# A change to a kernel

A Trainium2 kernel in raw Bass. Each change is traced through the code before it is run; then its result is given, and at the end why.

## The kernel

This version passes the check below. Parts that the changes do not touch are left out, as marked.

~~~python
import concourse.bass as bass
from concourse import mybir
from contextlib import ExitStack
HI, LO = 0, 1
TERMS = ((HI, HI), (HI, LO), (LO, HI))
def xattn_ffn(nc, x, ctx, wq, wk, wv, wo, ffn_w, ffn_b, gate_w, in_cs, out_cs, out):
    fp32 = mybir.dt.float32
    f32r = mybir.dt.float32r
    ALU = mybir.AluOpType
    ACT = mybir.ActivationFunctionType
    AX = mybir.AxisListType
    P = 128
    B, T, D = x.shape
    HC = D // P
    HEADS = wq.shape[1] // P
    G = wk.shape[1] // P
    QH = 4
    QUADS = HEADS // G // QH
    KEYS = 2 * T
    KC = KEYS // P
    E = gate_w.shape[0]
    HALF = 4
    NHALF = B // HALF
    UNITS = NHALF * QH
    PRE_UNITS = 2 * B + 2 * G * NHALF
    SCALE = float(P) ** -0.5
    EPS = 1e-5
    OS = 4
    es = ExitStack()
    with es:
        def sb(stack, name, shape, dt=fp32):
            return stack.enter_context(nc.sbuf_tensor(name, shape, dt))
        def sem(name):
            return es.enter_context(nc.semaphore(name))
        k_park = nc.dram_tensor("k_park", (G, P, B, 2, KEYS), fp32).ap()
        v_park = nc.dram_tensor("v_park", (G, P, B, 2, KC, P), fp32).ap()
        xT = sb(es, "xT", [P, 2, HC, B * T], f32r)
        acc = sb(es, "acc", [P, B, D])
# ... lines 39 to 66 left out
        with ExitStack() as att:
# ... lines 68 to 72 left out
            pT = sb(att, "pT", [P, 2, KC, QH, T], f32r)
            oT = sb(att, "oT", [P, 2, QH, T], f32r)
            yT = sb(att, "yT", [P, 2, HC, T])
            oscale = sb(att, "oscale", [P, OS, D])
            gmax = sb(att, "gmax", [P, 1])
            gexp = sb(att, "gexp", [P, E])
            gsum = sb(att, "gsum", [P, 1])
            grec = sb(att, "grec", [P, 1])
            route3 = sb(att, "route3", [P, P])
            routeT = sb(att, "routeT", [P, T], f32r)
        sgnT = wq_pair[:, HI]
        z_buf = raw_b[:, 0:2]
        z_pair = wq_pair[:, LO].rearrange("p (n s) (c t) -> p n s c t", n=2, c=HC)
        bank = [es.enter_context(nc.psum_tensor(f"bank{i}", [P, 512], fp32)) for i in range(8)]
        s_bank, t_bank, proj_bank = bank[0:2], bank[2:4], bank[6:8]
        av_bank, wo_bank = bank[4], bank[5]
        router_bank = [proj_bank[0]] * (B - 2) + t_bank
        oscale_bank = [proj_bank[1]] * (B - 1) + [proj_bank[0]]
        prod_bank = [proj_bank[1]] * (B - 4) + s_bank + [av_bank, wo_bank]
        x_in = [sem(f"x_in{b}") for b in range(B)]
        c_in = [sem(f"c_in{b}") for b in range(B)]
        wv_in = [sem(f"wv_in{c}") for c in range(HC)]
        wk_in, wq_in, wo_in, gate_in, bias_in, scales_in, ffn_in = (
            sem(n) for n in ("wk_in", "wq_in", "wo_in", "gate_in", "bias_in", "scales_in", "ffn_in"))
        k_in = [sem(f"k_in{b}") for b in range(B)]
        v_in = [sem(f"v_in{b}") for b in range(B)]
        v_parked = [sem(f"v_parked{i}") for i in range(2)]
        k_parked = [sem(f"k_parked{i}") for i in range(2)]
        out_stored = sem("out_stored")
        zeroed, const_ready = sem("zeroed"), sem("const_ready")
        scales_hi, scales_ready, route3_zeroed = (
            sem("scales_hi"), sem("scales_ready"), sem("route3_zeroed"))
        wv_hi, wv_lo, wk_hi, wk_lo, wq_hi, wq_lo, wo_hi, wo_lo = (
            sem(n) for n in ("wv_hi", "wv_lo", "wk_hi", "wk_lo", "wq_hi", "wq_lo", "wo_hi", "wo_lo"))
        stats_ready, mv_ready, rstd_ready, rstd_step, y_ready = (
            sem(n) for n in ("stats_ready", "mv_ready", "rstd_ready", "rstd_step", "y_ready"))
        xt_ready, xt_hi, xt_lo, ct_ready, ct_hi, ct_lo = (
            sem(n) for n in ("xt_ready", "xt_hi", "xt_lo", "ct_ready", "ct_hi", "ct_lo"))
        proj_ready, proj_hi, proj_lo = sem("proj_ready"), sem("proj_hi"), sem("proj_lo")
        s_ready, max_ready, exp_ready, rsum_ready, prob_ready, pt_ready, pt_hi, pt_lo = (
            [sem(f"{n}{p}") for p in range(2)]
            for n in ("s_ready", "max_ready", "exp_ready", "rsum_ready", "prob_ready", "pt_ready",
                      "pt_hi", "pt_lo"))
        av_ready, o_hi, o_lo, wo_ready, acc_ready = (
            sem(n) for n in ("av_ready", "o_hi", "o_lo", "wo_ready", "acc_ready"))
        sgn_step, sgn_ready, sgnt_ready, sgnt_copied, gatet_ready, gatet_copied = (
            sem(n) for n in ("sgn_step", "sgn_ready", "sgnt_ready", "sgnt_copied", "gatet_ready",
                             "gatet_copied"))
        yt_ready, yt_copied, logit_ready, gmax_ready, gexp_ready, grec_ready, route_ready = (
            sem(n) for n in ("yt_ready", "yt_copied", "logit_ready", "gmax_ready", "gexp_ready",
                             "grec_ready", "route_ready"))
        routet_ready, routet_copied, iscale_ready, oscale_ready, oscale_copied = (
            sem(n) for n in ("routet_ready", "routet_copied", "iscale_ready", "oscale_ready",
                             "oscale_copied"))
        route_hi = sem("route_hi")
        z_ready, z_hi, z_lo, ffn_ready, scaled_ready, bias_added, out_ready, last_out_ready = (
            sem(n) for n in ("z_ready", "z_hi", "z_lo", "ffn_ready", "scaled_ready", "bias_added",
                             "out_ready", "last_out_ready"))
        block = es.enter_context(nc.Block())
        def count(g, per_quad, qd, k):
            return g * (QUADS * per_quad) + (per_quad * qd + k)
        def following(g, qd):
            return (g, qd + 1) if qd + 1 < QUADS else (g + 1, 0)
        def steps(g, qd, k):
            return g * (QUADS * B) + (B * qd + k + 1)
        def open_loop(engine, *semaphores):
            for s in semaphores:
                engine.sem_inc(s, 1)
        @block.sync
        def _(sp):
            wq_v = wq.rearrange("(c p) n -> p c n", p=P)
            wo_v = wo.rearrange("(h p) n -> p h n", p=P)
            def words(pair):
                return pair.bitcast(fp32)
            def load_x(b):
                sp.dma_start(acc[:, b, :], x[b]).then_inc(x_in[b], 16)
            def load_c(b):
                sp.dma_start(craw[:, b, :], ctx[b]).then_inc(c_in[b], 16)
            def load_wq(g, quad):
                cols = bass.ds(g * (QUADS * QH * P) + quad * QH * P, QH * P)
                sp.dma_start(raw_a[:, :, :], wq_v[:, :, cols]).then_inc(wq_in, 16)
            def load_wo(g, quad):
                heads = bass.ds(g * (QUADS * QH) + quad * QH, QH)
                sp.dma_start(raw_b[:, :, :], wo_v[:, heads, :]).then_inc(wo_in, 16)
            def load_kv(g, b):
                sp.dma_start(words(kg[:, b, :, :]), k_park[bass.ds(g, 1), :, b, :, :].rearrange(
                    "a p s k -> p (a s) k")).then_inc(k_in[b], 16)
                sp.dma_start(words(vg[:, b, :, :, :]), v_park[bass.ds(g, 1), :, b, :, :, :].rearrange(
                    "a p s c k -> p (a s) c k")).then_inc(v_in[b], 16)
# ... lines 162 to 189 left out
            for u in range(G * NHALF):
                g, half = divmod(u, NHALF)
                sp.wait_ge(proj_lo, 2 * B + 2 * u + 2)
                sp.dma_start(k_park[g, :, half * HALF:(half + 1) * HALF].rearrange(
                    "p b s k -> p (b s k)"), words(k_stage[:, u % 2]).rearrange("p b s c k -> p (b s c k)")
                    ).then_inc(k_parked[u % 2], 16)
# ... lines 196 to 201 left out
            def group(g, last):
                for qd in range(QUADS):
                    if last and qd == QUADS - 1:
                        sp.wait_ge(wq_lo, count(g, HC, qd, HC))
                        sp.dma_start(raw_a[:, :, :], ffn_w.rearrange("(c p) n -> p c n", p=P)
                                     ).then_inc(ffn_in, 16)
                        break
                    sp.wait_ge(wq_lo, count(g, HC, qd, HC))
                    load_wq(g, qd + 1)
                    sp.wait_ge(wo_lo, count(g, QH, qd, QH))
                    load_wo(g, qd + 1)
                if not last:
                    qd = QUADS - 1
                    for b in range(B):
                        for p in range(2):
                            sp.wait_ge(s_ready[p], steps(g, qd, b + 1))
                        sp.wait_ge(av_ready, steps(g, qd, b + 1))
                        load_kv(g + 1, b)
            with sp.Fori(0, G - 1) as g:
                group(g, False)
            group(G - 1, True)
            for b in range(B):
                if b < B - 1:
                    sp.wait_ge(out_ready, b + 1)
                else:
                    sp.wait_ge(last_out_ready, 1)
                sp.dma_start(out[b], acc[:, b, :]).then_inc(out_stored, 16)
            sp.wait_ge(out_stored, 16 * B)
        @block.gpsimd
        def _(pool):
            open_loop(pool, *prob_ready)
            pool.memset(ident[:, :], 0.0).then_inc(zeroed, 1)
            pool.memset(neg_half[:, :], -0.5).then_inc(const_ready, 1)
            pool.memset(scales[:, :, :].bitcast(fp32), 0.0).then_inc(zeroed, 1)
            pool.wait_ge(zeroed, 1)
            pool.affine_select(out=ident[:, :], in_=ident[:, :], compare_op=ALU.not_equal, fill=1.0,
                               base=0, pattern=[[-1, P]], channel_multiplier=1
                               ).then_inc(const_ready, 1)
            def split_lo(pair, raw, c, hi_sem, hi_count, lo_sem):
                pool.wait_ge(hi_sem, hi_count)
                nc.gpsimd.tensor_tensor(pair[:, LO, c, :], raw[:, c, :], pair[:, HI, c, :],
                                        ALU.subtract).then_inc(lo_sem, 1)
            def make_rstd(i):
                step = 4 * i
                col = slice(i, i + 1)
                pool.wait_ge(mv_ready, i + 1)
                nc.gpsimd.tensor_scalar(vare[:, col], mv[:, i, 1:2], EPS, None, ALU.add
                                        ).then_inc(rstd_step, 1)
                pool.wait_ge(rstd_step, step + 1)
                nc.gpsimd.tensor_tensor(rstd0[:, col], vare[:, col], neg_half[:, :], ALU.pow
                                        ).then_inc(rstd_step, 1)
                pool.wait_ge(rstd_step, step + 2)
                nc.gpsimd.tensor_tensor(nwt[:, col], rstd0[:, col], rstd0[:, col], ALU.mult
                                        ).then_inc(rstd_step, 1)
                pool.wait_ge(rstd_step, step + 3)
                nc.gpsimd.tensor_tensor(nwt2[:, col], nwt[:, col], vare[:, col], ALU.mult
                                        ).then_inc(rstd_step, 1)
                pool.wait_ge(rstd_step, step + 4)
                nc.gpsimd.tensor_scalar(nwt3[:, col], nwt2[:, col], -0.5, 1.5, ALU.mult, ALU.add
                                        ).then_inc(rstd_ready, 1)
                pool.wait_ge(rstd_ready, 2 * i + 1)
                nc.gpsimd.tensor_tensor(rstd[:, col], rstd0[:, col], nwt3[:, col], ALU.mult
                                        ).then_inc(rstd_ready, 1)
            pool.wait_ge(const_ready, 2)
# ... lines 266 to 271 left out
            def normalise(g, qd, t, p):
                pool.wait_ge(exp_ready[p], steps(g, qd, t + 1))
                pool.wait_ge(rsum_ready[p], steps(g, qd, t + 1))
                nc.gpsimd.tensor_tensor(prob[:, p], prob[:, p],
                                        rsum[:, p].unsqueeze(2).to_broadcast([P, 2, KEYS]),
                                        ALU.mult).then_inc(prob_ready[p], 1)
            def bias_add(b):
                pool.wait_ge(y_ready, B + b + 1)
                nc.gpsimd.tensor_tensor(acc[:, b], acc[:, b], bias_b[:, :], ALU.add
                                        ).then_inc(bias_added, 1)
            def ffn_add(b):
                pool.wait_ge(scaled_ready, b + 1)
                pool.wait_ge(bias_added, b + 1)
                nc.gpsimd.tensor_tensor(acc[:, b], acc[:, b], oscale[:, b % OS], ALU.add
                                        ).then_inc(out_ready, 1)
            def step(g, qd, t):
                if t + 1 < B:
                    for p in range(2):
                        normalise(g, qd, t + 1, p)
                if 1 <= t <= HC:
                    split_lo(wq_pair, raw_a, t - 1, wq_hi, count(g, HC, qd, HC + t), wq_lo)
            def last_quad_step(t):
                g, qd = G - 1, QUADS - 1
                if t + 1 < B:
                    normalise(g, qd, t + 1, 0)
                if t >= 2:
                    bias_add(t - 2)
                if t + 1 < B:
                    normalise(g, qd, t + 1, 1)
                if t >= 1:
                    make_rstd(B + t - 1)
                if 3 <= t < B - 1:
                    ffn_add(t - 3)
            def group(g, last):
                for qd in range(QUADS):
                    for h in range(QH):
                        split_lo(wo_pair, raw_b, h, wo_hi, count(g, QH, qd, h + 1), wo_lo)
                    for p in range(2):
                        normalise(g, qd, 0, p)
                    for t in range(B):
                        if last and qd == QUADS - 1:
                            last_quad_step(t)
                        else:
                            step(g, qd, t)
# ... lines 316 to 326 left out
        def _(act):
            open_loop(act, *exp_ready, *pt_hi, o_hi)
            def copy(dst, src):
                return nc.scalar.activation(dst, src, ACT.Copy)
            def split_hi(pair, raw, c, sem_):
                copy(pair[:, HI, c, :], raw[:, c, :]).then_inc(sem_, 1)
            def xt_half(b):
                act.wait_ge(xt_ready, b + 1)
                copy(xT[:, HI, :, b * T:(b + 1) * T],
                     t_bank[0][:, :].rearrange("p (c t) -> p c t", c=HC)).then_inc(xt_hi, 1)
            def ct_half(b):
                act.wait_ge(ct_ready, b + 1)
                copy(cT[:, HI, :, b * T:(b + 1) * T],
                     t_bank[1][:, :].rearrange("p (c t) -> p c t", c=HC)).then_inc(ct_hi, 1)
# ... lines 341 to 384 left out
            def q_half(g, qd, u):
                half, h = divmod(u, QH)
                act.wait_ge(proj_ready, count(g, UNITS, qd, PRE_UNITS + u + 1))
                act.wait_ge(s_ready[h // 2], steps(g, qd, 0))
                nc.scalar.activation(qT[:, HI, h, half * 512:(half + 1) * 512],
                                     proj_bank[u % 2][:, :], ACT.Copy, scale=SCALE
                                     ).then_inc(proj_hi, 1)
            def exps(g, qd, t, p):
                act.wait_ge(max_ready[p], steps(g, qd, t + 1))
                act.wait_ge(pt_ready[p], steps(g, qd, t))
                for j in range(2):
                    ins = nc.scalar.activation(prob[:, p, j], s_bank[p][:, j * KEYS:(j + 1) * KEYS],
                                               ACT.Exp, bias=nmax[:, p, j:j + 1],
                                               accum_out=esum[:, p, j:j + 1])
                ins.then_inc(exp_ready[p], 1)
            def pt_half(g, qd, t, p):
                act.wait_ge(pt_ready[p], steps(g, qd, t + 1))
                act.wait_ge(av_ready, steps(g, qd, t))
                copy(pT[:, HI, :, 2 * p:2 * p + 2, :],
                     t_bank[p][:, :].rearrange("p (c h t) -> p c h t", c=KC, h=2)
                     ).then_inc(pt_hi[p], 1)
            def o_half(g, qd, t):
                act.wait_ge(av_ready, steps(g, qd, t + 1))
                act.wait_ge(wo_ready, steps(g, qd, t))
                copy(oT[:, HI].rearrange("p h t -> p (h t)"), av_bank[:, :]).then_inc(o_hi, 1)
            def sgn_copy(c):
                act.wait_ge(sgnt_ready, c + 1)
                copy(sgnT[:, c, :], proj_bank[c % 2][:, :]).then_inc(sgnt_copied, 1)
            def routet_copy(b):
                act.wait_ge(routet_ready, b + 1)
                act.wait_ge(oscale_ready, b)
                copy(routeT[:, :], router_bank[b][:, 0:T]).then_inc(routet_copied, 1)
            def oscale_copy(b):
                act.wait_ge(oscale_ready, b + 1)
                if b >= OS:
                    act.wait_ge(out_ready, b - OS + 1)
                copy(oscale[:, b % OS], oscale_bank[b][:, :]).then_inc(oscale_copied, 1)
            def z_half(b):
                act.wait_ge(z_ready, b + 1)
                if b >= 2:
                    act.wait_ge(ffn_ready, b - 1)
                copy(z_pair[:, b % 2, HI], z_buf[:, b % 2].rearrange("p (c t) -> p c t", c=HC)
                     ).then_inc(z_hi, 1)
            def yt_copy(b):
                act.wait_ge(yt_ready, b + 1)
                if b >= 2:
                    act.wait_ge(z_ready, b - 1)
                    act.wait_ge(logit_ready, b - 1)
                copy(yT[:, b % 2], router_bank[b][:, :].rearrange("p (c t) -> p c t", c=HC)
                     ).then_inc(yt_copied, 1)
            def gate_exp(b):
                act.wait_ge(gmax_ready, b + 1)
                nc.scalar.activation(gexp[:, :], router_bank[b][:, 0:E], ACT.Exp, bias=gmax[:, :],
                                     accum_out=gsum[:, :]).then_inc(gexp_ready, 1)
            def step(g, qd, t):
                pt_half(g, qd, t, 0)
                if t + 1 < B:
                    exps(g, qd, t + 1, 0)
                pt_half(g, qd, t, 1)
                if t + 1 < B:
                    exps(g, qd, t + 1, 1)
                if t == 0:
                    q_half(g, qd, UNITS - 1)
                if t == B - 1:
                    q_half(*following(g, qd), 0)
                if 1 <= t <= HC:
                    if t == 1:
                        act.wait_ge(wq_in, 16 * count(g, 1, qd, 2))
                    split_hi(wq_pair, raw_a, t - 1, wq_hi)
                o_half(g, qd, t)
            def last_quad_step(t):
# ... lines 456 to 476 left out
                if t == 0:
                    q_half(g, qd, UNITS - 1)
                if b >= 0 and t + 1 < B:
                    routet_copy(b)
                o_half(g, qd, t)
                if b >= 0 and t + 1 < B:
                    oscale_copy(b)
            def group(g, last):
                for qd in range(QUADS):
                    q_half(g, qd, 2)
                    q_half(g, qd, 3)
                    act.wait_ge(wo_in, 16 * count(g, 1, qd, 1))
                    act.wait_ge(wo_ready, steps(g, qd, 0))
                    for h in range(QH):
                        split_hi(wo_pair, raw_b, h, wo_hi)
                    exps(g, qd, 0, 0)
                    q_half(g, qd, 4)
                    exps(g, qd, 0, 1)
                    q_half(g, qd, 5)
                    q_half(g, qd, 6)
                    final = last and qd == QUADS - 1
                    for t in range(B):
                        if final:
                            last_quad_step(t)
                        else:
                            step(g, qd, t)
                    if not final:
                        q_half(*following(g, qd), 1)
            q_half(0, 0, 0)
            q_half(0, 0, 1)
            with act.Fori(0, G - 1) as g:
                group(g, False)
            group(G - 1, True)
            gate_exp(B - 3)
            routet_copy(B - 3)
            yt_copy(B - 2)
            oscale_copy(B - 3)
            gate_exp(B - 2)
            z_half(B - 3)
            yt_copy(B - 1)
            gate_exp(B - 1)
            routet_copy(B - 2)
            routet_copy(B - 1)
            z_half(B - 2)
            z_half(B - 1)
            oscale_copy(B - 2)
            oscale_copy(B - 1)
        @block.vector
        def _(dve):
            open_loop(dve, *max_ready, *rsum_ready, *pt_lo, o_lo, acc_ready)
            def subtract(dst, a, b):
                return nc.vector.tensor_tensor(dst, a, b, ALU.subtract)
            def layer_stats(i, b):
                nc.vector.bn_stats(stats[:, i % 2], acc[:, b, :]).then_inc(stats_ready, 1)
                dve.wait_ge(stats_ready, i + 1)
                nc.vector.bn_aggr(mv[:, i], stats[:, i % 2]).then_inc(mv_ready, 1)
            def layer_norm(i, b):
                dve.wait_ge(rstd_ready, 2 * i + 2)
                nc.vector.tensor_scalar(y[:, i % 2], acc[:, b, :], mv[:, i, 0:1], rstd[:, i:i + 1],
                                        ALU.subtract, ALU.mult).then_inc(y_ready, 1)
            def xt_rest(b):
                dve.wait_ge(xt_hi, b + 1)
                part = xT[:, :, :, b * T:(b + 1) * T]
                subtract(part[:, LO], t_bank[0][:, :].rearrange("p (c t) -> p c t", c=HC),
                         part[:, HI]).then_inc(xt_lo, 1)
            def ct_rest(b):
                dve.wait_ge(ct_hi, b + 1)
                part = cT[:, :, :, b * T:(b + 1) * T]
                subtract(part[:, LO], t_bank[1][:, :].rearrange("p (c t) -> p c t", c=HC),
                         part[:, HI]).then_inc(ct_lo, 1)
            ct_rest(0)
            dve.wait_ge(x_in[0], 16)
            layer_stats(0, 0)
            for c in range(HC):
# ... lines 551 to 554 left out
                dve.wait_ge(wv_hi, c + 1)
                subtract(wv_pair[:, LO, c, :], raw_a[:, c, :], wv_pair[:, HI, c, :]
                         ).then_inc(wv_lo, 1)
            xt_rest(0)
            layer_norm(1, 1)
            for b in range(B):
                for kc in range(KC):
# ... lines 562 to 572 left out
                    subtract(v_stage[:, b % 2, :, LO, kc, :],
                             proj_bank[n % 2][:, :].rearrange("p (g d) -> p g d", g=G),
                             v_stage[:, b % 2, :, HI, kc, :]).then_inc(proj_lo, 1)
            for u in range(G * NHALF):
                if u == 6:
                    dve.wait_ge(scales_hi, 3)
                    subtract(scales[32:32 + E], y[32:32 + E], scales[32:32 + E]).then_inc(scales_ready, 1)
                for kc in range(KC):
                    n = 2 * B + 2 * u + kc
                    dve.wait_ge(proj_hi, n + 1)
                    subtract(k_stage[:, u % 2, :, LO, kc, :],
                             proj_bank[n % 2][:, :].rearrange("p (b t) -> p b t", b=HALF),
                             k_stage[:, u % 2, :, HI, kc, :]).then_inc(proj_lo, 1)
            def q_rest(g, qd, u):
                half, h = divmod(u, QH)
                dve.wait_ge(proj_hi, count(g, UNITS, qd, PRE_UNITS + u + 1))
                cols = slice(half * 512, (half + 1) * 512)
                nc.vector.scalar_tensor_tensor(qT[:, LO, h, cols], proj_bank[u % 2][:, :], SCALE,
                                               qT[:, HI, h, cols], ALU.mult, ALU.subtract
                                               ).then_inc(proj_lo, 1)
            def row_max(g, qd, t, p):
                dve.wait_ge(s_ready[p], steps(g, qd, t + 1))
                nc.vector.tensor_reduce(nmax[:, p], s_bank[p][:, :].rearrange(
                    "p (h k) -> p h k", h=2), AX.X, ALU.max, negate=True).then_inc(max_ready[p], 1)
            def row_recip(g, qd, t, p):
                dve.wait_ge(exp_ready[p], steps(g, qd, t + 1))
                dve.wait_ge(prob_ready[p], steps(g, qd, t))
                nc.vector.reciprocal(rsum[:, p], esum[:, p]).then_inc(rsum_ready[p], 1)
            def pt_rest(g, qd, t, p):
                dve.wait_ge(pt_hi[p], steps(g, qd, t + 1))
                part = pT[:, :, :, 2 * p:2 * p + 2, :]
                subtract(part[:, LO], t_bank[p][:, :].rearrange("p (c h t) -> p c h t", c=KC, h=2),
                         part[:, HI]).then_inc(pt_lo[p], 1)
            def accumulate(g, qd, t):
                dve.wait_ge(wo_ready, steps(g, qd, t + 1))
                nc.vector.tensor_tensor(acc[:, t], wo_bank[:, :], acc[:, t], ALU.add
                                        ).then_inc(acc_ready, 1)
            def o_rest(g, qd, t):
                dve.wait_ge(o_hi, steps(g, qd, t + 1))
                subtract(oT[:, LO].rearrange("p h t -> p (h t)"), av_bank[:, :],
                         oT[:, HI].rearrange("p h t -> p (h t)")).then_inc(o_lo, 1)
            def sgn(c):
                if c == 0:
                    dve.wait_ge(ffn_in, 16)
                    dve.wait_ge(scales_ready, 1)
                else:
                    dve.wait_ge(sgn_ready, c)
                nc.vector.tensor_scalar(y[:, 0], raw_a[:, c], 0.0, None, ALU.is_lt
                                        ).then_inc(sgn_step, 1)
                dve.wait_ge(sgn_step, c + 1)
                nc.vector.scalar_tensor_tensor(raw_a[:, c], raw_a[:, c], 0.0, y[:, 0],
                                               ALU.is_gt, ALU.subtract).then_inc(sgn_ready, 1)
            def ffn_stats(b):
                dve.wait_ge(acc_ready, steps(G - 1, QUADS - 1, b + 1))
                layer_stats(B + b, b)
            def ffn_norm(b):
                if b >= 2:
                    dve.wait_ge(yt_ready, b - 1)
                layer_norm(B + b, b)
            def z_make(b):
                dve.wait_ge(iscale_ready, b + 1)
                if b == 0:
                    dve.wait_ge(wo_lo, count(G - 1, QH, QUADS - 1, QH))
                elif b >= 2:
                    dve.wait_ge(z_lo, b - 1)
                nc.vector.tensor_tensor(z_buf[:, b % 2], router_bank[b][:, :],
                                        yT[:, b % 2].rearrange("p c t -> p (c t)"), ALU.mult
                                        ).then_inc(z_ready, 1)
            def z_rest(b):
                dve.wait_ge(z_hi, b + 1)
                subtract(z_pair[:, b % 2, LO], z_buf[:, b % 2].rearrange("p (c t) -> p c t", c=HC),
                         z_pair[:, b % 2, HI]).then_inc(z_lo, 1)
            def gate_max(b):
                dve.wait_ge(logit_ready, b + 1)
                if b >= 1:
                    dve.wait_ge(gexp_ready, b)
                nc.vector.tensor_reduce(gmax[:, :], router_bank[b][:, 0:E], AX.X, ALU.max, negate=True
                                        ).then_inc(gmax_ready, 1)
            def gate_route(b):
                dve.wait_ge(gexp_ready, b + 1)
                nc.vector.reciprocal(grec[:, :], gsum[:, :]).then_inc(grec_ready, 1)
                dve.wait_ge(grec_ready, b + 1)
                if b >= 1:
                    dve.wait_ge(routet_ready, b)
                blocks = route3[:, :].bitcast(f32r).rearrange("p (r e) -> p r e", r=4)
                nc.vector.tensor_scalar(blocks[:, 0:2, 0:E],
                                        gexp[:, :].unsqueeze(1).to_broadcast([P, 2, E]),
                                        grec[:, :], None, ALU.mult).then_inc(route_hi, 1)
                dve.wait_ge(route_hi, b + 1)
                nc.vector.scalar_tensor_tensor(blocks[:, 2, 0:E], gexp[:, :], grec[:, :],
                                               blocks[:, 0, 0:E], ALU.mult, ALU.subtract
                                               ).then_inc(route_ready, 1)
            def ffn_scale(b):
                dve.wait_ge(ffn_ready, b + 1)
                dve.wait_ge(oscale_copied, b + 1)
                nc.vector.tensor_tensor(oscale[:, b % OS], prod_bank[b][:, :], oscale[:, b % OS], ALU.mult
                                        ).then_inc(scaled_ready, 1)
            def last_out(b):
                dve.wait_ge(scaled_ready, b + 1)
                dve.wait_ge(bias_added, b + 1)
                nc.vector.tensor_tensor(acc[:, b], acc[:, b], oscale[:, b % OS], ALU.add
                                        ).then_inc(last_out_ready, 1)
            def step(g, qd, t):
                if t + 1 < B:
                    row_max(g, qd, t + 1, 0)
                pt_rest(g, qd, t, 0)
                if t + 1 < B:
                    row_recip(g, qd, t + 1, 0)
                    row_max(g, qd, t + 1, 1)
                pt_rest(g, qd, t, 1)
                if t + 1 < B:
                    row_recip(g, qd, t + 1, 1)
                if t == 0:
                    q_rest(g, qd, UNITS - 1)
                if t == B - 1:
                    q_rest(*following(g, qd), 0)
                if t >= 1:
                    accumulate(g, qd, t - 1)
                o_rest(g, qd, t)
            def last_quad_step(t):
                g, qd, b = G - 1, QUADS - 1, t - 2
                if t + 1 < B:
                    row_max(g, qd, t + 1, 0)
                if b >= 0:
                    ffn_norm(b)
                if b >= 1:
                    z_rest(b - 1)
                pt_rest(g, qd, t, 0)
                if t + 1 < B:
                    row_recip(g, qd, t + 1, 0)
                    if b >= 1:
                        ffn_scale(b - 1)
                    row_max(g, qd, t + 1, 1)
                    if b >= 0:
# ... lines 707 to 716 left out
                o_rest(g, qd, t)
                if b >= 0 and t + 1 < B:
                    z_make(b)
            def group(g, last):
                for qd in range(QUADS):
                    final = last and qd == QUADS - 1
                    q_rest(g, qd, 2)
                    if final:
                        sgn(0)
                    q_rest(g, qd, 3)
                    row_max(g, qd, 0, 0)
                    if final:
                        sgn(1)
                    q_rest(g, qd, 4)
                    row_max(g, qd, 0, 1)
                    row_recip(g, qd, 0, 0)
                    row_recip(g, qd, 0, 1)
                    if final:
                        sgn(2)
                    q_rest(g, qd, 5)
                    if final:
                        sgn(3)
                        dve.wait_ge(route3_zeroed, 1)
                    q_rest(g, qd, 6)
                    for t in range(B):
                        if final:
                            last_quad_step(t)
                        else:
                            step(g, qd, t)
                    if not final:
                        q_rest(*following(g, qd), 1)
                        accumulate(g, qd, B - 1)
            q_rest(0, 0, 0)
            q_rest(0, 0, 1)
            with dve.Fori(0, G - 1) as g:
                group(g, False)
            group(G - 1, True)
            gate_max(B - 3)
            ffn_norm(B - 2)
            gate_route(B - 3)
            accumulate(G - 1, QUADS - 1, B - 1)
            ffn_stats(B - 1)
            z_make(B - 3)
            gate_max(B - 2)
            ffn_norm(B - 1)
            z_rest(B - 3)
            gate_route(B - 2)
            ffn_scale(B - 4)
            gate_max(B - 1)
            gate_route(B - 1)
            ffn_scale(B - 3)
            z_make(B - 2)
            z_make(B - 1)
            z_rest(B - 2)
            z_rest(B - 1)
            ffn_scale(B - 2)
            ffn_scale(B - 1)
            last_out(B - 1)
        @block.tensor
        def _(pe):
            open_loop(pe, *s_ready, *pt_ready, av_ready, wo_ready)
            def product(dst, left, right, chunks, landing=None, ahead={}):
                n = 0
                for i, (a, b) in enumerate(((HI, HI), (LO, HI), (HI, LO))):
                    if i in ahead:
                        ahead[i]()
                    for c in range(chunks):
                        if landing and i != 1:
                            pe.wait_ge(landing[b], c + 1)
                        last = nc.tensor.matmul(dst, left(a, c), right(b, c), start=(n == 0),
                                                stop=(n == 3 * chunks - 1))
                        n += 1
                return last
            def xt_transpose(b):
                pe.wait_ge(y_ready, b + 1)
                pe.wait_ge(xt_lo, b)
                for c in range(HC):
                    last = nc.tensor.transpose(t_bank[0][:, c * T:(c + 1) * T],
                                               y[:, b % 2, c * P:(c + 1) * P], ident[:, :])
                last.then_inc(xt_ready, 1)
            def ct_transpose(b):
                pe.wait_ge(c_in[b], 16)
                pe.wait_ge(ct_lo, b)
                for c in range(HC):
                    last = nc.tensor.transpose(t_bank[1][:, c * T:(c + 1) * T],
                                               craw[:, b, c * P:(c + 1) * P], ident[:, :])
                last.then_inc(ct_ready, 1)
            pe.wait_ge(const_ready, 2)
            ct_transpose(0)
            for b in range(B):
                for kc, (src, lo_sem) in enumerate(((cT, ct_lo), (xT, xt_lo))):
                    n = 2 * b + kc
                    if n == 0:
                        pe.wait_ge(ct_hi, 1)
                    else:
                        pe.wait_ge(lo_sem, b + 1)
                    if n >= 2:
                        pe.wait_ge(proj_lo, n - 1)
                    product(proj_bank[n % 2][:, :],
                            lambda s, c: src[:, s, c, b * T:(b + 1) * T],
                            lambda s, c: wv_pair[:, s, c, :], HC,
                            (wv_hi, wv_lo) if n == 0 else None,
                            {1: lambda: pe.wait_ge(ct_lo, 1), 2: lambda: xt_transpose(0)}
                            if n == 0 else {}
# ... lines 821 to 840 left out
            def q_unit(g, qd, u):
                half, h = divmod(u, QH)
                if u == 0:
                    pe.wait_ge(wq_lo, count(g, HC, qd, HC))
                pe.wait_ge(proj_lo, count(g, UNITS, qd, PRE_UNITS + u - 1))
                product(proj_bank[u % 2][:, :],
                        lambda s, c: wq_pair[:, s, c, h * P:(h + 1) * P],
                        lambda s, c: xT[:, s, c, half * 512:(half + 1) * 512], HC
                        ).then_inc(proj_ready, 1)
            def scores(g, qd, t, p):
                if t % HALF == 0:
                    pe.wait_ge(proj_lo, count(g, UNITS, qd, PRE_UNITS + QH * (t // HALF) + 2 * p + 2))
                if qd == 0 and p == 0:
                    pe.wait_ge(k_in[t], 16 * (g + 1))
                pe.wait_ge(exp_ready[p], steps(g, qd, t))
                for j in range(2):
                    h = 2 * p + j
                    last = product(s_bank[p][:, j * KEYS:(j + 1) * KEYS],
                                   lambda s, c: qT[:, s, h, t * T:(t + 1) * T],
                                   lambda s, c: kg[:, t, s, :], 1)
                last.then_inc(s_ready[p], 1)
            def transposes(g, qd, t, p):
                pe.wait_ge(prob_ready[p], steps(g, qd, t + 1))
                pe.wait_ge(pt_lo[p], steps(g, qd, t))
                for kc in range(KC):
                    for j in range(2):
                        at = (2 * kc + j) * T
                        last = nc.tensor.transpose(t_bank[p][:, at:at + T],
                                                   prob[:, p, j, kc * P:(kc + 1) * P], ident[:, :])
                last.then_inc(pt_ready[p], 1)
# ... lines 871 to 887 left out
            def project_out(g, qd, t, heads):
                if heads[0] == 0:
                    if t == 0:
                        pe.wait_ge(wo_lo, count(g, QH, qd, QH))
                    pe.wait_ge(acc_ready, steps(g, qd, t))
                    pe.wait_ge(o_hi, steps(g, qd, t + 1))
                for s, w in TERMS:
# ... lines 895 to 903 left out
            def sgn_transpose(c):
                pe.wait_ge(sgn_ready, HC)
                if c >= 2:
                    pe.wait_ge(sgnt_copied, c - 1)
                else:
                    pe.wait_ge(proj_lo, count(G - 1, UNITS, QUADS - 1, PRE_UNITS + UNITS))
                for r in range(HC):
                    last = nc.tensor.transpose(proj_bank[c % 2][:, r * P:(r + 1) * P],
                                               raw_a[:, r, c * P:(c + 1) * P], ident[:, :])
                last.then_inc(sgnt_ready, 1)
            def y_transpose(b):
                pe.wait_ge(y_ready, B + b + 1)
                if b == 0:
                    pe.wait_ge(sgnt_copied, HC)
                elif b < B - 2:
                    pe.wait_ge(z_ready, b)
                else:
                    pe.wait_ge(pt_lo[b - (B - 2)], steps(G - 1, QUADS - 1, B))
                for c in range(HC):
                    last = nc.tensor.transpose(router_bank[b][:, c * T:(c + 1) * T],
                                               y[:, b % 2, c * P:(c + 1) * P], ident[:, :])
                last.then_inc(yt_ready, 1)
            def logits(b):
                pe.wait_ge(yt_copied, b + 1)
                for c in range(HC):
                    last = nc.tensor.matmul(router_bank[b][:, 0:E], yT[:, b % 2, c, :],
                                            gateT[:, c, :], start=(c == 0), stop=(c == HC - 1))
                last.then_inc(logit_ready, 1)
            def route_transpose(b):
                pe.wait_ge(route_ready, b + 1)
                nc.tensor.transpose(router_bank[b][:, 0:T], route3[:, :], ident[:, :]
                                    ).then_inc(routet_ready, 1)
            def channel_scales(b):
                pe.wait_ge(routet_copied, b + 1)
                for c in range(HC):
                    last = nc.tensor.matmul(router_bank[b][:, c * T:(c + 1) * T],
                                            scales[:, 0, c * P:(c + 1) * P], routeT[:, :],
                                            start=True, stop=True)
                last.then_inc(iscale_ready, 1)
                if 1 <= b <= B - 4:
                    pe.wait_ge(scaled_ready, b)
                elif B - 4 < b < B - 1:
                    pe.wait_ge(oscale_copied, b)
                elif b == B - 1:
                    pe.wait_ge(z_ready, B - 2)
                nc.tensor.matmul(oscale_bank[b][:, :], routeT[:, :], scales[:, 1, :], start=True,
                                 stop=True).then_inc(oscale_ready, 1)
            def ffn_product(b, parts=(HI, LO)):
                for s in parts:
                    if s == LO:
                        pe.wait_ge(z_lo, b + 1)
                    else:
                        if b < B - 4:
                            pe.wait_ge(oscale_copied, b + 1)
                        elif b < B - 2:
                            pe.wait_ge(exp_ready[b - (B - 4)], steps(G - 1, QUADS - 1, B))
                        elif b == B - 2:
                            pe.wait_ge(o_lo, steps(G - 1, QUADS - 1, B))
                        else:
                            pe.wait_ge(acc_ready, steps(G - 1, QUADS - 1, B))
                        pe.wait_ge(z_hi, b + 1)
                    for c in range(HC):
                        last = nc.tensor.matmul(prod_bank[b][:, :], z_pair[:, b % 2, s, c, :],
                                                sgnT[:, c, :], start=(s == HI and c == 0),
                                                stop=(s == LO and c == HC - 1))
                    if s == LO:
                        last.then_inc(ffn_ready, 1)
            def step(g, qd, t):
                if t + 1 < B:
                    scores(g, qd, t + 1, 0)
                transposes(g, qd, t, 0)
                if 1 <= t < B - 1:
                    project_out(g, qd, t - 1, (0, 1))
                if t + 1 < B:
                    scores(g, qd, t + 1, 1)
                transposes(g, qd, t, 1)
                if t == 0:
                    q_unit(g, qd, UNITS - 1)
                elif t < B - 1:
                    project_out(g, qd, t - 1, (2, 3))
                else:
                    q_unit(*following(g, qd), 0)
                    project_out(g, qd, t - 1, range(QH))
                attend(g, qd, t)
            def last_quad_step(t):
                g, qd, b = G - 1, QUADS - 1, t - 2
                if t + 1 < B:
                    scores(g, qd, t + 1, 0)
# ... lines 992 to 999 left out
                if t == B - 1:
                    project_out(g, qd, t - 1, (2, 3))
                if b >= 1 and t + 1 < B:
                    ffn_product(b - 1, (HI,))
                if b >= 0:
                    y_transpose(b)
                if b >= 1 and t + 1 < B:
                    ffn_product(b - 1, (LO,))
                if t + 1 < B:
                    scores(g, qd, t + 1, 1)
# ... lines 1010 to 1012 left out
                if t == 0:
                    q_unit(g, qd, UNITS - 1)
                elif t + 1 < B:
                    project_out(g, qd, t - 1, (2, 3))
                if t == 1:
                    sgn_transpose(2)
                    sgn_transpose(3)
                if b >= 0 and t + 1 < B:
                    route_transpose(b)
                attend(g, qd, t)
                if b >= 0 and t + 1 < B:
                    channel_scales(b)
            def group(g, last):
                for qd in range(QUADS):
                    q_unit(g, qd, 2)
                    q_unit(g, qd, 3)
                    scores(g, qd, 0, 0)
                    q_unit(g, qd, 4)
                    scores(g, qd, 0, 1)
                    q_unit(g, qd, 5)
                    q_unit(g, qd, 6)
                    final = last and qd == QUADS - 1
                    for t in range(B):
                        if final:
                            last_quad_step(t)
                        else:
                            step(g, qd, t)
                    if not final:
                        q_unit(*following(g, qd), 1)
                        project_out(g, qd, B - 1, range(QH))
            q_unit(0, 0, 0)
            q_unit(0, 0, 1)
            pe.wait_ge(gatet_copied, 1)
            with pe.Fori(0, G - 1) as g:
                group(g, False)
            pe.wait_ge(scales_ready, 1)
            group(G - 1, True)
            logits(B - 3)
            project_out(G - 1, QUADS - 1, B - 1, range(QH))
            route_transpose(B - 3)
            y_transpose(B - 2)
            channel_scales(B - 3)
            logits(B - 2)
            ffn_product(B - 4)
            y_transpose(B - 1)
            ffn_product(B - 3, (HI,))
            logits(B - 1)
            route_transpose(B - 2)
            ffn_product(B - 3, (LO,))
            channel_scales(B - 2)
            route_transpose(B - 1)
            channel_scales(B - 1)
            ffn_product(B - 2)
            ffn_product(B - 1)
_INS = ["x", "ctx_4096", "L0_xattn_Wq", "L0_xattn_Wk", "L0_xattn_Wv", "L0_xattn_Wo", "L0_ffn_weight",
        "L0_ffn_bias", "L0_ffn_gate_w", "L0_ffn_in_channel_scale", "L0_ffn_out_channel_scale"]
def kernel(**inputs):
    import numpy as np
    import concourse.bacc as bacc
    from concourse.bass_utils import run_bass_kernel_spmd
    nc = bacc.Bacc("TRN2", target_bir_lowering=False, num_devices=1)
    arrays, args = {}, []
    for name in _INS:
        a = np.ascontiguousarray(inputs[name])
        arrays[f"in_{name}"] = a
        args.append(nc.dram_tensor(f"in_{name}", a.shape, mybir.dt.from_np(a.dtype),
                                   kind="ExternalInput").ap())
    args.append(nc.dram_tensor("out_y", arrays["in_x"].shape, mybir.dt.float32,
                               kind="ExternalOutput").ap())
    xattn_ffn(nc, *args)
    result = run_bass_kernel_spmd(nc, [arrays], core_ids=[0])
    return result.results[0]["out_y"]
~~~

## The check

Each version is built for the chip and then run in the instruction-level simulator with its race detector on. The run must end, and the outputs must be finite and agree with the reference within bounds. A version can fail by a data race, a semaphore race, a deadlock, NaN or inf, wrong values, a read of memory that it has not written, or a refusal by the build. The simulator fills memory that was never written with NaN and refuses most reads of bytes that still belong to an earlier tile.

## Change 1, to the kernel above

~~~diff
--- before.py
+++ after.py
@@ -88,7 +88,7 @@
         av_bank, wo_bank = bank[4], bank[5]
         router_bank = [proj_bank[0]] * (B - 2) + t_bank
         oscale_bank = [proj_bank[1]] * (B - 1) + [proj_bank[0]]
-        prod_bank = [proj_bank[1]] * (B - 4) + s_bank + [av_bank, wo_bank]
+        prod_bank = [proj_bank[1]] * (B - 4) + s_bank + [av_bank, wo_bank, s_bank[0]]
         x_in = [sem(f"x_in{b}") for b in range(B)]
         c_in = [sem(f"c_in{b}") for b in range(B)]
         wv_in = [sem(f"wv_in{c}") for c in range(HC)]
@@ -133,6 +133,8 @@
             return g * (QUADS * per_quad) + (per_quad * qd + k)
         def following(g, qd):
             return (g, qd + 1) if qd + 1 < QUADS else (g + 1, 0)
+        def out_cols(half):
+            return slice(0, D) if half is None else slice(half * D // 2, (half + 1) * D // 2)
         def steps(g, qd, k):
             return g * (QUADS * B) + (B * qd + k + 1)
         def open_loop(engine, *semaphores):
@@ -220,13 +222,14 @@
             with sp.Fori(0, G - 1) as g:
                 group(g, False)
             group(G - 1, True)
-            for b in range(B):
-                if b < B - 1:
-                    sp.wait_ge(out_ready, b + 1)
-                else:
-                    sp.wait_ge(last_out_ready, 1)
+            for b in range(B - 1):
+                sp.wait_ge(out_ready, b + 1)
                 sp.dma_start(out[b], acc[:, b, :]).then_inc(out_stored, 16)
-            sp.wait_ge(out_stored, 16 * B)
+            for half in range(2):
+                cols = out_cols(half)
+                sp.wait_ge(last_out_ready, half + 1)
+                sp.dma_start(out[B - 1][:, cols], acc[:, B - 1, cols]).then_inc(out_stored, 16)
+            sp.wait_ge(out_stored, 16 * (B + 1))
         @block.gpsimd
         def _(pool):
             open_loop(pool, *prob_ready)
@@ -514,12 +517,12 @@
             gate_exp(B - 2)
             z_half(B - 3)
             yt_copy(B - 1)
+            routet_copy(B - 2)
             gate_exp(B - 1)
-            routet_copy(B - 2)
+            z_half(B - 2)
             routet_copy(B - 1)
-            z_half(B - 2)
+            oscale_copy(B - 2)
             z_half(B - 1)
-            oscale_copy(B - 2)
             oscale_copy(B - 1)
         @block.vector
         def _(dve):
@@ -662,16 +665,19 @@
                 nc.vector.scalar_tensor_tensor(blocks[:, 2, 0:E], gexp[:, :], grec[:, :],
                                                blocks[:, 0, 0:E], ALU.mult, ALU.subtract
                                                ).then_inc(route_ready, 1)
-            def ffn_scale(b):
-                dve.wait_ge(ffn_ready, b + 1)
+            def ffn_scale(b, half=0):
+                cols = out_cols(half if b == B - 1 else None)
+                dve.wait_ge(ffn_ready, b + 1 + half)
                 dve.wait_ge(oscale_copied, b + 1)
-                nc.vector.tensor_tensor(oscale[:, b % OS], prod_bank[b][:, :], oscale[:, b % OS], ALU.mult
+                nc.vector.tensor_tensor(oscale[:, b % OS, cols], prod_bank[b + half][:, cols],
+                                        oscale[:, b % OS, cols], ALU.mult
                                         ).then_inc(scaled_ready, 1)
-            def last_out(b):
-                dve.wait_ge(scaled_ready, b + 1)
+            def last_out(b, half):
+                cols = out_cols(half)
+                dve.wait_ge(scaled_ready, b + 1 + half)
                 dve.wait_ge(bias_added, b + 1)
-                nc.vector.tensor_tensor(acc[:, b], acc[:, b], oscale[:, b % OS], ALU.add
-                                        ).then_inc(last_out_ready, 1)
+                nc.vector.tensor_tensor(acc[:, b, cols], acc[:, b, cols], oscale[:, b % OS, cols],
+                                        ALU.add).then_inc(last_out_ready, 1)
             def step(g, qd, t):
                 if t + 1 < B:
                     row_max(g, qd, t + 1, 0)
@@ -763,15 +769,16 @@
             gate_route(B - 2)
             ffn_scale(B - 4)
             gate_max(B - 1)
+            z_make(B - 2)
             gate_route(B - 1)
+            z_rest(B - 2)
             ffn_scale(B - 3)
-            z_make(B - 2)
             z_make(B - 1)
-            z_rest(B - 2)
             z_rest(B - 1)
             ffn_scale(B - 2)
-            ffn_scale(B - 1)
-            last_out(B - 1)
+            for half in range(2):
+                ffn_scale(B - 1, half)
+                last_out(B - 1, half)
         @block.tensor
         def _(pe):
             open_loop(pe, *s_ready, *pt_ready, av_ready, wo_ready)
@@ -948,7 +955,9 @@
                     pe.wait_ge(z_ready, B - 2)
                 nc.tensor.matmul(oscale_bank[b][:, :], routeT[:, :], scales[:, 1, :], start=True,
                                  stop=True).then_inc(oscale_ready, 1)
-            def ffn_product(b, parts=(HI, LO)):
+            def ffn_product(b, parts=(HI, LO), half=None):
+                cols = out_cols(half)
+                dst = prod_bank[b + (half or 0)]
                 for s in parts:
                     if s == LO:
                         pe.wait_ge(z_lo, b + 1)
@@ -959,12 +968,14 @@
                             pe.wait_ge(exp_ready[b - (B - 4)], steps(G - 1, QUADS - 1, B))
                         elif b == B - 2:
                             pe.wait_ge(o_lo, steps(G - 1, QUADS - 1, B))
+                        elif not half:
+                            pe.wait_ge(acc_ready, steps(G - 1, QUADS - 1, B))
                         else:
-                            pe.wait_ge(acc_ready, steps(G - 1, QUADS - 1, B))
+                            pe.wait_ge(scaled_ready, B - 3)
                         pe.wait_ge(z_hi, b + 1)
                     for c in range(HC):
-                        last = nc.tensor.matmul(prod_bank[b][:, :], z_pair[:, b % 2, s, c, :],
-                                                sgnT[:, c, :], start=(s == HI and c == 0),
+                        last = nc.tensor.matmul(dst[:, cols], z_pair[:, b % 2, s, c, :],
+                                                sgnT[:, c, cols], start=(s == HI and c == 0),
                                                 stop=(s == LO and c == HC - 1))
                     if s == LO:
                         last.then_inc(ffn_ready, 1)
@@ -1056,14 +1067,16 @@
             ffn_product(B - 4)
             y_transpose(B - 1)
             ffn_product(B - 3, (HI,))
+            route_transpose(B - 2)
             logits(B - 1)
-            route_transpose(B - 2)
+            channel_scales(B - 2)
             ffn_product(B - 3, (LO,))
-            channel_scales(B - 2)
             route_transpose(B - 1)
+            ffn_product(B - 2, (HI,))
             channel_scales(B - 1)
-            ffn_product(B - 2)
-            ffn_product(B - 1)
+            ffn_product(B - 2, (LO,))
+            for half in range(2):
+                ffn_product(B - 1, half=half)
 _INS = ["x", "ctx_4096", "L0_xattn_Wq", "L0_xattn_Wk", "L0_xattn_Wv", "L0_xattn_Wo", "L0_ffn_weight",
         "L0_ffn_bias", "L0_ffn_gate_w", "L0_ffn_in_channel_scale", "L0_ffn_out_channel_scale"]
 def kernel(**inputs):
~~~

### Trace

1. The hunks, in order.
- `prod_bank` gains entry B, `s_bank[0]` (bank 0).
- `out_cols(half)` gives the column halves of D.
- Sync: `out[B-1]` is stored in two halves on `last_out_ready` 1 and 2; the final wait becomes `16 * (B + 1)`.
- Scalar tail reordered: `routet_copy`, `gate_exp`, `z_half`, `oscale_copy`.
- `ffn_scale` and `last_out` take `half`; waits on `ffn_ready` and `scaled_ready` shift by `half`.
- Vector tail reordered; the last item is done per half.
- `ffn_product` takes `half`, writes `dst[:, cols]`; half 1 waits `scaled_ready >= B - 3`.
- Tensor tail reordered; `ffn_product(B - 2)` is split into HI and LO; the last item is done per half.

2. Numbers. `oscale_bank[b][:, :]` (512 columns) fills `oscale[:, b % OS]`, so D = 512 and HC = 4. `xT` columns go in halves of 512 with HALF = 4, so T = 128. B is not printed; B = 8 is taken, which gives two such halves. Banks for items 4..7: router 6, 6, 2, 3; oscale 7, 7, 7, 6; prod 0, 1, 4, 5, and prod[8] = 0. `half * D // 2` parses as `(half * D) // 2`: 0:256 and 256:512.

3. Can the new orders deadlock? `last_quad_step` is partly left out. By the printed lines the loop ends with `y_transpose(5)`, `ffn_norm(5)`, `z_rest(4)`, `z_make(4)`, `oscale_copy(4)`, `ffn_scale(3)`. The prefix of each tail is unchanged up to PE `ffn_product(5, HI)`, ACT `yt_copy(7)`, DVE `gate_max(7)`. From there:
- PE `route_transpose(6)` needs `route_ready` 7 from `gate_route(6)`, in the prefix. `logits(7)` needs `yt_copy(7)`, in the prefix.
- ACT `routet_copy(6)` needs `routet_ready` 7 and `oscale_ready` 6: met. DVE `gate_max(7)` needs `logit_ready` 8: met.
- PE `channel_scales(6)` needs `routet_copied` 7, then `oscale_copied` 6 from the prefix. ACT `gate_exp(7)` follows `gate_max(7)`.
- DVE `z_make(6)` needs `iscale_ready` 7 and `z_lo` 5; `gate_route(7)` needs `gexp_ready` 8.
- PE `ffn_product(5, LO)` needs `z_lo` 6 from `z_rest(5)` in the prefix; `ffn_ready` becomes 6.
- ACT `z_half(6)` (`z_ready` 7, `ffn_ready` 5), DVE `z_rest(6)`, PE `route_transpose(7)`, ACT `routet_copy(7)` (`oscale_ready` 7), PE `ffn_product(6, HI)` (`z_hi` 7), `channel_scales(7)`.
- ACT `oscale_copy(6)` needs `out_ready` 3 (Pool `ffn_add(2)`, in the loop at t = 5). DVE `ffn_scale(5)`, `z_make(7)` (`iscale_ready` 8, `z_lo` 6). ACT `z_half(7)` (`ffn_ready` 6), DVE `z_rest(7)`, ACT `oscale_copy(7)` (`out_ready` 4, `ffn_add(3)` at t = 6).
- PE `ffn_product(6, LO)` makes `ffn_ready` 7, the halves 8 and 9. Every wait has its producer earlier, so no cycle forms.

4. Counter order. Each counter keeps its item order: `routet_ready`, `z_ready`, `z_hi`, `z_lo`, `iscale_ready` run 6 then 7; `scaled_ready` is 5 after item 4, 6, 7, then 8 and 9 for the halves. `last_out(7, 0)` waits 8, `last_out(7, 1)` waits 9, which is the same-engine wait on the `oscale` half just written. Pool's tail is left out; counts up to 7 that `ffn_add(4..6)` uses keep their meaning. Stores: 7 + 2 = 9 DMAs, `16 * 9` = 144, and the only wait is on the full total.

5. Bank 0 reuse. The last reader is `ffn_scale(4)`, which takes `scaled_ready` to 5 = `B - 3`; `ffn_product(7, half=1)` waits exactly that before `start=True` on columns 256:512. Its reader `ffn_scale(7, 1)` waits `ffn_ready` 9 and reads `prod_bank[8][:, 256:512]`, the columns written. The halves sit in banks 5 and 0, so DVE reading half 0 never shares a bank with PE writing half 1. The Trainium skill page "PSUM — Partial Sum Buffer" warns that disjoint columns of one bank would collide; the extra entry avoids that. Half 0 keeps the `acc_ready` wait for bank 5, since `not 0` is true.

6. Interleaved accumulation. Between `ffn_product(5, HI)` and LO on bank 1 come writes to banks 2, 3, 2 and 7. Between `ffn_product(6, HI)` and LO on bank 4 come banks 3 and 6. No `start=True` lands in an open group's bank, so the written-bits survive.

7. Bank 2 (item 6). `route_transpose(6)` waits `route_ready` 7, behind `gate_exp(6)` and `gate_max(6)`. `channel_scales(6)` waits on the `routet_copy(6)` read; `z_make(6)` waits `iscale_ready` 7. Bank 3 follows the same chain for item 7. Bank 7: `channel_scales(6)` waits `oscale_copied` 6; `oscale_copy(6)` waits `oscale_ready` 7. Bank 6: `channel_scales(7)` waits `z_ready` 6, the last read by `z_make(5)`.

8. Single-slot buffers. Is `routeT` overwritten early? `routet_copy(7)` waits `oscale_ready` 7, the last PE read for item 6; `routet_copy(6)` waits 6. `route3`: `gate_route(7)` waits `routet_ready` 7. `gmax`: `gate_max(7)` waits `gexp_ready` 7.
Is `gexp`/`gsum` rewritten by `gate_exp(7)` while `gate_route(6)` still reads? Its printed wait is `gmax_ready` 8. `gate_max(7)` waits `logit_ready` 8, and `logits(7)` now follows `pe.wait_ge(route_ready, 7)` in `route_transpose(6)`. That increment sits on the last read of `gexp`. ACT also has `routet_copy(6)` ahead, waiting `routet_ready` 7. A semaphore chain now covers the read.

9. The z buffers. `z_make(6)` writes `z_buf` slot 0 after `z_lo` 5, which covers `z_rest(4)` and, through `z_hi`, `z_half(4)`. `z_make(7)` writes slot 1 after `z_lo` 6. `z_half(6)` writes `z_pair` slot 0 HI after `ffn_ready` 5; `z_rest(6)` inherits that through `z_hi` 7. `z_half(7)` waits `ffn_ready` 6, the end of item 5 on slot 1. PE reads HI after `z_hi >= b + 1` and LO after `z_lo >= b + 1`, in both halves. `z_make(6)` reads `yT` slot 0, written by `yt_copy(6)`, ordered through `logits(6)` and `iscale_ready` 7. `z_rest(6)`, now close behind `z_make(6)`, reads `z_buf` through `z_ready` 7 and `z_hi` 7.

10. `oscale` and `acc`. Item 7 uses slot 3; both `ffn_scale` halves wait `oscale_copied` 8. The store of `acc[:, 7, 0:256]` may run beside `last_out(7, 1)` on 256:512, which are disjoint bytes. Both `last_out` calls wait `bias_added` 8.

11. Operand legality. Halved matmuls have 256 fp32 output columns inside one bank, at an aligned offset of 1024 bytes, with a contiguous `sgnT[:, c, cols]` on 128 partitions. Any width rule for `float32r` operands: the Trainium skill does not say. `ffn_scale` has one PSUM input. The stores move 1 KiB runs per partition. No space grows.

12. Weighing. No cycle, miscount or unordered access turned up. The riskiest new access is the PE write into bank 0 for half 1, closed by `pe.wait_ge(scaled_ready, B - 3)`; next is `gexp` reuse, closed in step 8. The residual risk lies in the left-out lines. The version should pass.

Verdict before the run: it passes the check (chance of passing: 88 in 100).

### Result

The version passed the check.

## Why change 1 passed

A near version failed with a data race:

~~~text
PsumBankConflict: PSUM bank conflict (core 0): DVE READ(bank5) and the earlier PE WRITE(bank5) both use PSUM bank 5, partitions 0-31, and nothing orders them: the earlier instruction is PE instruction #3852 and engine DVE is only synchronized with PE instructions through #3844.
Prior Instruction I-6075 :  PE Matmult out=[dt.float32@bank5_set+256:[[512, 128], [1, 256]]] in=[dt.float32r@wq_pair_set+1792:[[4096, 128], [1, 256]], dt.float32r@wq_pair_set+3968:[[4096, 128], [1, 128]]] start_tensor_calc=False stop_tensor_calc=True tile_size=(128, 128) tile_position=(0, 0)  update:S[ffn_ready]++1
[cut]
~~~

From that version to this one:

~~~diff
--- before.py
+++ after.py
@@ -89,5 +89,5 @@
         router_bank = [proj_bank[0]] * (B - 2) + t_bank
         oscale_bank = [proj_bank[1]] * (B - 1) + [proj_bank[0]]
-        prod_bank = [proj_bank[1]] * (B - 4) + s_bank + [av_bank, wo_bank]
+        prod_bank = [proj_bank[1]] * (B - 4) + s_bank + [av_bank, wo_bank, s_bank[0]]
         x_in = [sem(f"x_in{b}") for b in range(B)]
         c_in = [sem(f"c_in{b}") for b in range(B)]
@@ -670,5 +670,5 @@
                 dve.wait_ge(ffn_ready, b + 1 + half)
                 dve.wait_ge(oscale_copied, b + 1)
-                nc.vector.tensor_tensor(oscale[:, b % OS, cols], prod_bank[b][:, cols],
+                nc.vector.tensor_tensor(oscale[:, b % OS, cols], prod_bank[b + half][:, cols],
                                         oscale[:, b % OS, cols], ALU.mult
                                         ).then_inc(scaled_ready, 1)
@@ -958,4 +958,5 @@
             def ffn_product(b, parts=(HI, LO), half=None):
                 cols = out_cols(half)
+                dst = prod_bank[b + (half or 0)]
                 for s in parts:
                     if s == LO:
@@ -968,9 +969,11 @@
                         elif b == B - 2:
                             pe.wait_ge(o_lo, steps(G - 1, QUADS - 1, B))
+                        elif not half:
+                            pe.wait_ge(acc_ready, steps(G - 1, QUADS - 1, B))
                         else:
-                            pe.wait_ge(acc_ready, steps(G - 1, QUADS - 1, B))
+                            pe.wait_ge(scaled_ready, B - 3)
                         pe.wait_ge(z_hi, b + 1)
                     for c in range(HC):
-                        last = nc.tensor.matmul(prod_bank[b][:, cols], z_pair[:, b % 2, s, c, :],
+                        last = nc.tensor.matmul(dst[:, cols], z_pair[:, b % 2, s, c, :],
                                                 sgnT[:, c, cols], start=(s == HI and c == 0),
                                                 stop=(s == LO and c == HC - 1))
~~~

The riskiest place is the split of the last item's FFN product into two column halves. `ffn_scale(B - 1, 0)` starts reading half 0 once `ffn_ready` reaches `b + 1 + half`, while TensorE goes straight on to half 1.

The near version wrote both halves to `prod_bank[b][:, cols]`, which is `wo_bank`, bank 5. Its message names the PE side: a matmul into `bank5_set+256`, 256 columns wide, with `stop_tensor_calc=True` and the `ffn_ready` update, so the last matmul of half 1. The DVE instruction is cut from the message, but the code leaves only `ffn_scale(B - 1, 0)`, whose wait covers only half 0: DVE is synchronized with PE through #3844, eight instructions before #3852, and half 1 has eight matmuls.

The deciding rule is in the message and in the Trainium skill, "PSUM — Partial Sum Buffer": two engines on one bank and quadrant at once collide even on disjoint columns.

This version separates the banks: `dst = prod_bank[b + (half or 0)]` sends half 1 to the new entry `s_bank[0]`, bank 0, and `prod_bank[b + half][:, cols]` reads it there. Bank 0 last held the product of item `B - 4`; `pe.wait_ge(scaled_ready, B - 3)` holds the write until `ffn_scale(B - 4)` has read it. A version without that wait: not run. The pass is the simulator's; the chip: not run.

The trace in hindsight. Step 5 decided it: halves in banks 5 and 0, with bank 0 released by `scaled_ready` at `B - 3` = 5. The near version's message confirms bank 5, offset 256 and width 256.

Step 2 took B = 8 from the 512-column halves, not from a printed shape. Step 3 inferred the counter values at loop exit from the partly left-out `last_quad_step`; steps 4 and 10 rested on Pool's left-out tail for `out_ready` and `bias_added` 8. The pass shows that these waits are met, though B itself stays unprinted, and settles step 11's doubt about 256-wide `float32r` operands for the build and the simulator only.

To carry over. When a matmul output is split into column halves so that another engine reads the first half while TensorE writes the second, check that the halves lie in different PSUM banks. Check also that the borrowed bank's first write waits on its last reader's semaphore count.
